# A change to a kernel

A Trainium2 kernel in Tile. Each change is traced through the code before it is run; then its result is given, and at the end why.

## The inputs

From the reference program:

~~~python
kernel_name = 'mk_conv_attn_hybrid_d4_conv_nchw96_8ba86c'
~~~

The reference program's inputs, by name, type and shape:

~~~text
x: float32 [4, 96, 64, 64]
L0_conv_ln_g: float32 [2, 96]
L0_conv_ln_b: float32 [2, 96]
L0_conv_in_w: float32 [2, 96, 384]
L0_conv_conv_w: float32 [2, 192, 4]
L0_conv_conv_b: float32 [2, 192]
L0_conv_xproj_w: float32 [2, 192, 38]
L0_conv_dt_w: float32 [2, 6, 192]
L0_conv_dt_b: float32 [2, 192]
L0_conv_A_log: float32 [2, 192, 16]
L0_conv_Dp: float32 [2, 192]
L0_conv_out_w: float32 [2, 192, 96]
L0_conv_gp_w: float32 [96, 96]
L0_conv_gp_b: float32 [96]
L0_conv_fus_w: float32 [96, 192]
L0_conv_fus_b: float32 [96]
L0_conv_bn_g: float32 [96]
L0_conv_bn_b: float32 [96]
L1_conv_conv_w: float32 [96, 1, 7, 7]
L1_conv_conv_b: float32 [96]
L1_conv_ln_g: float32 [96]
L1_conv_ln_b: float32 [96]
L1_conv_w1: float32 [96, 384]
L1_conv_b1: float32 [384]
L1_conv_w2: float32 [384, 96]
L1_conv_b2: float32 [96]
L1_conv_layer_scale: float32 [96, 1, 1]
L2_attn_Wqkv: float32 [96, 288]
L2_attn_bqkv: float32 [288]
L2_attn_Wff: float32 [96, 96]
L2_attn_bff: float32 [96]
L2_ffn_W1: float32 [384, 96]
L2_ffn_b1: float32 [384]
L2_ffn_W2: float32 [96, 384]
L2_ffn_b2: float32 [96]
L3_attn_w1: float32 [192, 96]
L3_attn_bn1_gamma: float32 [192]
L3_attn_bn1_beta: float32 [192]
L3_attn_bn1_mean: float32 [192]
L3_attn_bn1_var: float32 [192]
L3_attn_r: float32 [192, 192]
L3_attn_i: float32 [192, 192]
L3_attn_rb: float32 [192]
L3_attn_ib: float32 [192]
L3_attn_w2: float32 [96, 192]
L3_attn_bn2_gamma: float32 [96]
L3_attn_bn2_beta: float32 [96]
L3_attn_bn2_mean: float32 [96]
L3_attn_bn2_var: float32 [96]
L3_ffn_W1: float32 [384, 96]
L3_ffn_b1: float32 [384]
L3_ffn_W2: float32 [96, 384]
L3_ffn_b2: float32 [96]
~~~

## The kernel

This version passes the check below. Parts that the changes do not touch are left out, as marked.

~~~python
from contextlib import ExitStack
import numpy as np
import concourse.bass as bass
import concourse.tile as tile
from concourse import mybir
from concourse.masks import make_identity
F32 = mybir.dt.float32
F16 = mybir.dt.float16
F8 = mybir.dt.float8e5
BF16 = mybir.dt.bfloat16
AF = mybir.ActivationFunctionType
ALU = mybir.AluOpType
PSUM = bass.MemoryType.PSUM
DRAM = bass.MemoryType.DRAM
B, C, HW, L = 4, 96, 64, 4096
NT = B * L
T = 1024
NSC = L // T
MB = 512
EPS = 1e-5
DIN, NST, DTR = 192, 16, 6
HID = 384
# ... lines 23 to 26 left out
for _name, _w in (
    [(f"{k}{i}", w) for i in range(2) for k, w in (("ln_g", 1), ("ln_b", 1))]
    + [("gp_b", 1), ("fus_b", 1), ("bn_g", 1), ("bn_b", 1)]
    + [("c_b", 1), ("c_ln_g", 1), ("c_ln_b", 1), ("c_b2", 1), ("c_ls", 1)]
    + [("bff", 1), ("f2_b2", 1), ("f3_b2", 1), ("g2", 1), ("be2", 1), ("m2", 1), ("v2", 1)]
):
    V96[_name] = (_n, _w)
    _n += _w
# ... lines 35 to 41 stand in the diff
class Net:
    def __init__(self, tc, ins, out):
        self.tc, self.nc, self.ins, self.out = tc, tc.nc, ins, out
    def v(self, name, j=0, w=1):
        a = V96[name][0] + j
        return self.vec[:, a : a + w]
    def v128(self, name, j=0, w=1):
        a = V128[name][0] + j
        return self.vec128[:, a : a + w]
    def rsqrt(self, pool, src, name):
        nc = self.nc
        p, n = src.shape
# ... lines 54 to 57 left out
    def consts(self, ctx):
        tc, nc, ins = self.tc, self.nc, self.ins
        pool = ctx.enter_context(tc.tile_pool(name="const", bufs=1))
# ... lines 61 to 69 left out
        self.ident = pool.tile([128, 128], F32, name="ident")
        make_identity(nc, self.ident)
        self.center = pool.tile([C, C], F32, name="center")
        nc.vector.tensor_scalar_add(self.center, self.ident[:C, :C], -1.0 / C)
# ... lines 74 to 76 left out
    def layer0(self, dram, scratch):
        tc, nc, ins = self.tc, self.nc, self.ins
        x_in = ins["x"]
        with ExitStack() as ctx:
# ... lines 81 to 87 stand in the diff
                t = pool.tile(shape, dtype, name=name)
                nc.sync.dma_start(t, ins[name])
                return t
            def small(rows, cols):
                return psum.tile([128, MB], F32, name="w_ps", tag="ps")[:rows, :cols]
            w_x = cp.tile([C + 1, 2, 4, DIN], F32, name="w_x")
# ... lines 94 to 107 stand in the diff
            fbias = cp.tile([C, B], F32, name="fbias")
            pooled = cp.tile([C, B * NSC], F32, name="pooled")
            with tc.tile_pool(name="l0s", bufs=1) as wk:
                in_w = load(wk, "in_w", [C, 2, HID])
                nc.scalar.activation(nega, self.v128("A", 0, 48), AF.Exp)
                nc.vector.tensor_scalar_mul(nega, nega, -1.0)
                row = load(wk, "conv_rows", [1, 2 * 4 * DIN])
                one = wk.tile([1, C + 1], F32, name="one")
                nc.vector.memset(one, 1.0)
                rows = wk.tile([C + 1, 2 * 4 * DIN], F32, name="conv_taps")
                for a in range(0, 2 * 4 * DIN, MB):
                    ps = small(C + 1, MB)
                    nc.tensor.matmul(ps, one, row[:, a : a + MB], start=True, stop=True)
                    nc.scalar.copy(rows[:, a : a + MB], ps)
                rows = rows.rearrange("p (i k d) -> p i k d", i=2, k=4)
                bias = wk.tile([C + 1, 2, DIN], F32, name="conv_bias")
                nc.sync.dma_start(bias[C:], ins["conv_bias"])
                aug = wk.tile([C, C + 1], F32, name="aug")
                for i in range(2):
                    nc.vector.tensor_scalar_mul(aug[:, :C], self.ident[:C, :C], self.v(f"ln_g{i}"))
                    nc.vector.tensor_copy(aug[:, C:], self.v(f"ln_b{i}"))
                    ps = small(C + 1, HID)
                    nc.tensor.matmul(ps, aug, in_w[:, i], start=True, stop=True)
                    for k in range(4):
# ... lines 132 to 146 stand in the diff
            n = cp.tile([C + 1, T + 3], F32, name="n")
            nc.vector.memset(n[C:], 1.0)
            dbl = cp.tile([97 + DTR, T], F32, name="dbl")
            nc.vector.memset(dbl[C:], 1.0)
            r3s = [cp.tile([C, T], BF16, name=f"r3{k}") for k in range(2)]
            for r3 in r3s:
                nc.vector.memset(r3, 0.0)
            xd = dram.tile([C, B, T], F32, name="xd")
            halves = [slice(a, a + MB) for a in range(0, T, MB)]
            AHEAD = 3
            def tile_ps(rows=C):
                return psum.tile([128, MB], F32, name="ps", tag="ps")[:rows]
            def mm(ps, w, rhs, start=True, stop=True, shift=0, **kw):
# ... lines 160 to 190 stand in the diff
                for b in range(B):
                    for s in range(NSC):
                        xt = wk.tile([128, T + 1], F32, name="gp_x", tag="hs", bufs=9)[:C, :T]
                        nc.sync.dma_start(xt, x_in[b, :, s * T : (s + 1) * T])
# ... lines 195 to 197 left out
                pool4 = cp.tile([C, B], F32, name="pool4")
# ... lines 199 to 201 left out
                gp = cp.tile([C, B], F32, name="gp")
# ... lines 203 to 205 left out
                nc.tensor.matmul(ps, fus[:, 1, :], gp, start=True, stop=True)
# ... lines 207 to 212 left out
            def first_stage(k):
                b, s, i = items[k]
                m = made[k]
                steps = {}
                def at_slot(t):
                    def keep(f):
                        steps.setdefault(t - 24, []).append(f)
                    return keep
                @at_slot(-10)
# ... lines 222 to 227 left out
                @at_slot(-6)
                def _():
                    m["ps"] = [tile_ps(), tile_ps()]
                    for at, ps in zip(halves, m["ps"]):
                        nc.tensor.matmul(ps, self.center, m["xn"][:, at], start=True, stop=True)
                @at_slot(-5)
                def _():
                    m["sq"] = wk.tile([C, T], F32, name="sq", tag="sq")
                    for at, ps in zip(halves, m["ps"]):
                        nc.scalar.activation(m["sq"][:, at], ps, AF.Square)
                        nc.scalar.copy(n[:C, 3 + at.start : 3 + at.stop], ps)
                @at_slot(-4)
                def _():
                    m["ps"] = [tile_ps(), tile_ps()]
                    for at, ps in zip(halves, m["ps"]):
                        nc.tensor.matmul(ps, self.ones, m["sq"][:, at], start=True, stop=True)
                @at_slot(-3)
# ... lines 245 to 248 left out
                @at_slot(-2)
                def _():
                    for at, ps in zip(halves, m["ps"]):
                        x = n[:C, 3 + at.start : 3 + at.stop]
# ... lines 253 to 287 stand in the diff
                        nc.scalar.copy(dbl[:nb, at], ps[:nb])
                    cd = m["cd"] = dram.tile([2 * NST, T], F32, name="cd", tag="cd", bufs=2)
                    nc.sync.dma_start(cd, dbl[: 2 * NST])
                def less(r):
                    for at, ps in zip(halves, m["ps"]):
                        nc.tensor.matmul(ps[:C], part[:, r], r3[:, at], start=False, stop=True, skip_group_check=True)
                def next_part(r):
                    rows = slice(32 * r + 32, 32 * r + 64)
# ... lines 296 to 350 stand in the diff
                for s4 in range(4):
                    nc.sync.dma_start(
                        t[32 * s4 : 32 * s4 + 32], made["cd"][row + s4 : row + s4 + 1].to_broadcast([32, T])
# ... lines 354 to 380 stand in the diff
                mm(x, sel_b[:, order[t][1], :], made[k]["r3"])
                u = psum_x.tile([128, T], F32, name="u", tag="xu")
                return x, u
            def exp(m):
                k, t = divmod(m, NTL)
                h, g, j = order[t]
                col = items[k][2] * 24 + column(t)
# ... lines 388 to 391 left out
                made[k]["da", t] = da
                nc.scalar.activation(da, made[k]["dd", h, j], AF.Exp, scale=nega[:, col : col + 1])
            def times_b(m):
                k, t = divmod(m, NTL)
                h, g, j = order[t]
                u = made[k]["u", t] = wk.tile([128, T], F32, name="up", tag="up", bufs=2)
                nc.gpsimd.tensor_mul(u, made[k]["ud", h, j], made[k]["brep", g])
            def scan(m, x, u):
                k, t = divmod(m, NTL)
                b, s, i = items[k]
                h, g, j = order[t]
                if on_pool(m):
                    u = made[k].pop(("u", t))
                else:
                    nc.vector.tensor_mul(u, made[k]["ud", h, j], x)
                hs = made[k]["hs", t] = wk.tile([128, T + 1], F32, name="hs", tag="hs", bufs=9)
                col = column(t)
                st = state[:, b, i, col : col + 1]
                nc.vector.tensor_tensor_scan(hs[:, 1:], made[k].pop(("da", t)), u, 0.0 if s == 0 else st, ALU.mult, ALU.add)
            def times_c(m):
                k, t = divmod(m, NTL)
                hs = made[k]["hs", t]
                nc.gpsimd.tensor_mul(hs[:, :T], hs[:, 1:], made[k]["crep", order[t][1]])
            def keep_state(m):
                k, t = divmod(m, NTL)
                b, s, i = items[k]
# ... lines 418 to 456 stand in the diff
                        nc.scalar.activation(o[:, at], ps, AF.Identity, bias=fbias[:, b : b + 1])
# ... lines 458 to 481 stand in the diff
                    if 1 <= m <= last:
# ... lines 483 to 512 stand in the diff
            r = self.rsqrt(cp, mv[:, 1:2], "bn_r")
            nc.vector.tensor_mul(self.osc, r, self.v("bn_g"))
            nc.vector.tensor_mul(r, mv[:, 0:1], self.osc)
            nc.vector.tensor_sub(self.osh, self.v("bn_b"), r)
    def consts2(self, wk, small):
        tc, nc, ins = self.tc, self.nc, self.ins
        pool = self.pool2
        def load(name, shape, dtype=F32):
            t = pool.tile(shape, dtype, name=name)
            nc.sync.dma_start(t, ins[name])
            return t
        self.c_w1 = load("c_w1", [C, HID])
        self.c_w2 = load("c_w2", [128, 3, C])
        self.c_b1 = pool.tile([128, 3], F32, name="c_b1s")
        ps = small(128, 4)
# ... lines 528 to 531 left out
        nc.vector.tensor_add(self.c_b1, self.v128("c_b1", 0, 3), ps[:, :3])
# ... lines 533 to 539 left out
        self.wkv = load("wkv", [C + 1, 2 * C])
        self.wqt = load("wqt", [C, C + 1])
        self.wff = load("wff", [C, C])
        self.mask = load("mask", [C, C])
        self.ffn = {}
        for k in ("f2", "f3"):
            a = wk.tile([C, HID], F32, name="w1raw", tag="raww1")
            nc.sync.dma_start(a, ins[f"{k}_w1"])
            w1 = pool.tile([C, HID], F8, name=f"{k}w1q")
            nc.vector.tensor_copy(w1, a, saturate=False)
# ... lines 550 to 555 left out
            for b, src in ((b1, self.v128(f"{k}_b1", 0, 3)), (b2, self.v(f"{k}_b2"))):
                q = wk.tile(list(b.shape), F8, name="bq", tag=f"bq{b.shape[0]}{k}")
                nc.vector.tensor_copy(q, src, saturate=False)
                nc.vector.tensor_copy(b, q)
            self.ffn[k] = (w1, w2, b1, b2)
        self.a_w1 = load("a_w1", [C + 1, NF])
        rows = wk.tile([C + 1, 4, NF], F32, name="bn1_rows")
        nc.sync.dma_start(rows, ins["bn1_rows"].partition_broadcast(C + 1))
        s1 = wk.tile([C + 1, NF], F32, name="bn1_s")
        nc.scalar.activation(s1, rows[:, 3, :], AF.Sqrt, bias=self.eps[: C + 1])
        nc.vector.reciprocal(s1, s1)
        nc.vector.tensor_mul(s1, s1, rows[:, 0, :])
        nc.vector.tensor_mul(self.a_w1[:C], self.a_w1[:C], s1[:C])
        shift = wk.tile([C + 1, NF], F32, name="bn1_b")
        nc.vector.tensor_mul(shift, s1, rows[:, 2, :])
        nc.vector.tensor_sub(self.a_w1[C:], rows[C:, 1, :], shift[C:])
# ... lines 572 to 590 left out
    def layer1(self, scratch, t):
# ... lines 592 to 595 left out
        with ExitStack() as ctx:
# ... lines 597 to 599 left out
            with (
                tc.manual_schedule(engines=engines),
                tc.tile_pool(name="l1a", bufs=1) as wk,
                tc.tile_pool(name="l1ap", bufs=1, space=PSUM) as psum,
            ):
                for at in (slice(0, 2), slice(NR + 2, NR + 4)):
                    nc.gpsimd.memset(xt[:, :, :, at], 0.0)
                def tokens(b, s):
# ... lines 608 to 635 left out
                def load(g):
                    w = wk.tile([128, GC, 4, 128], F32, name="band", tag="band", bufs=3)
                    nc.sync.dma_start(w, ins["band"][g])
                    return w
# ... lines 640 to 669 left out
            psum = ctx.enter_context(tc.tile_pool(name="l1p", bufs=1, space=PSUM))
            acc, sq, xc, g = {}, {}, {}, {}
# ... lines 672 to 678 left out
            def centered(i):
# ... lines 680 to 683 left out
                xc[i] = wk.tile([C, MB], F32, name="xc", tag="xc", bufs=9)
# ... lines 685 to 699 left out
            def out(i):
                ps = psum.tile([C, MB], F32, name="m_ps", tag="m")
                for m in range(3):
                    nc.tensor.matmul(ps, self.c_w2[:, m, :], g[i][:, m, :], start=m == 0, stop=m == 2)
                g.pop(i)
                td = t[:, i * MB : (i + 1) * MB]
                nc.vector.scalar_tensor_tensor(td, ps, self.c_b2, td, ALU.add, ALU.add)
# ... lines 707 to 727 left out
    def norm_steps(self, t, wk, psum):
        nc = self.nc
        xc, sq, rs = {}, {}, {}
        def center(i):
            a = i * MB % NT
            xc[i] = psum.tile([C, MB], F32, name="xc_ps", tag="xc", bufs=3)
# ... lines 734 to 745 left out
    def layer2(self, t, h3):
# ... lines 747 to 750 left out
        with ExitStack() as ctx:
            wk = ctx.enter_context(tc.tile_pool(name="l2w", bufs=1))
            psum = ctx.enter_context(tc.tile_pool(name="l2p", bufs=1, space=PSUM))
# ... lines 754 to 758 left out
            hs = []
# ... lines 760 to 808 left out
            def out(i):
                ps = psum.tile([C, MB], F32, name="o_ps", tag="o")
                nc.tensor.matmul(ps, g[i // NB], block(i), start=True, stop=True)
                td = t[:, i * MB : (i + 1) * MB]
                nc.vector.scalar_tensor_tensor(td, ps, self.v("bff"), td, ALU.add, ALU.add)
# ... lines 814 to 846 left out
    def ffn_steps(self, k, t, wk, psum, tags, out=None):
        nc = self.nc
        w1, w2, b1, b2 = self.ffn[k]
# ... lines 850 to 879 left out
    def qffn(self, t, k, out):
# ... lines 881 to 883 left out
        with ExitStack() as ctx:
            wk = ctx.enter_context(tc.tile_pool(name=f"{k}w", bufs=2))
            psum = ctx.enter_context(tc.tile_pool(name=f"{k}p", bufs=1, space=PSUM))
# ... lines 887 to 901 left out
    def fourier(self, dram, t, h):
# ... lines 903 to 906 left out
        its = [(u, g) for u in range(len(units)) for g in range(0, CG, G)]
        with ExitStack() as ctx:
# ... lines 909 to 930 left out
            def norm(b):
# ... lines 932 to 934 left out
                order = steps[:1]
# ... lines 936 to 938 left out
            def w1(b, n):
# ... lines 940 to 1034 left out
            def over_k1(u, n, kept):
# ... lines 1036 to 1041 left out
                nc.scalar.copy(kept[u, n], ps.rearrange("p n a -> p (n a)"))
# ... lines 1043 to 1053 left out
            with tc.manual_schedule(engines=engines):
                for n in range(0, N2, 2):
                    w1(0, n)
                kept = {}
                for j in range(len(its) + 12):
                    main, fill = [], []
                    ub, k = divmod(j - 2 * PER, PER)
                    if j < len(its):
                        main.append(lambda j=j: over_n1(j))
                    blocks = [(ub, n) for n in (8 * k, 8 * k + 4)] if 0 <= ub < len(units) else []
                    if 2 <= j < len(its) + 2:
                        main.append(lambda j=j: fold(j - 2))
                    if blocks:
                        main.append(lambda: over_k1(*blocks[0], kept))
                    if 1 <= j < len(its) + 1:
                        main.append(lambda j=j: over_n2(j - 1))
                    if blocks:
                        main.append(lambda: (w2(*blocks[0], kept), over_k1(*blocks[1], kept)))
                    if 3 <= j < len(its) + 3:
                        main.append(lambda j=j: over_k2(j - 3))
                    if blocks:
                        main.append(lambda: w2(*blocks[1], kept))
                    u, k = divmod(j, PER)
                    if (j - 7) % PER == 0 and 0 <= (j - 7) // PER < len(units):
                        fill.append(lambda j=j: row64((j - 7) // PER))
                    if u + 2 < len(units):
# ... lines 1080 to 1083 left out
                        else:
                            fill += [lambda b=b, n=n: w1(b, n) for n in range(8 * k, 8 * k + 8, 2)]
# ... lines 1086 to 1092 left out
def build(tc, ins, out):
    net = Net(tc, ins, out)
    with ExitStack() as ctx:
        dram = ctx.enter_context(tc.tile_pool(name="dram", bufs=1, space=DRAM))
        scratch = dram.tile([C, NT], F32, name="scratch")
        net.consts(ctx)
        net.layer0(dram, scratch)
        net.pool2 = ctx.enter_context(tc.tile_pool(name="const2", bufs=1))
        tp = ctx.enter_context(tc.tile_pool(name="t", bufs=1))
        t = tp.tile([C, NT], F32, name="t")
        net.layer1(scratch, t)
        with tc.tile_pool(name="h3", bufs=1) as hp:
            h = hp.tile([C + 1, L], F32, name="h")
            net.layer2(t, h)
# ... lines 1107 to 1113 stand in the diff
    sel_b = np.stack([(k[:, None] % 32 == 4 * g + p[None] // 32) for g in range(4)], 1)
    sel_r = (p[:, None] % 32 == p[None, :32]).astype(f32)
    part = np.zeros((C, 2, C))
    for r in range(2):
        for q in range(r + 1, 3):
            part[32 * r : 32 * r + 32, r, 32 * q : 32 * q + 32] = -np.eye(32)
    mask = ((k[:, None] // 16 == k[None] // 16) * 0.25).astype(f32)
    a, k1 = np.arange(N1), np.arange(65)
    th = 2 * np.pi * np.outer(a, k1) / N1
    dft1 = np.concatenate([np.cos(th), -np.sin(th)], 1) / 64
    th = 2 * np.pi * np.outer(np.repeat(np.arange(N2), 4), k1) / L
    tre, tim = np.cos(th), -np.sin(th)
    twid = np.stack([np.concatenate([tre, tre], 1), np.concatenate([tim, -tim], 1)], 1)
    m = np.arange(N2)
    th = 2 * np.pi * np.outer(m, m) / N2
    eye = np.eye(4)
    bc, bs = np.kron(np.cos(th), eye), np.kron(np.sin(th), eye)
    dft2 = np.concatenate([-bs, bc, bs], 1)
    th = np.pi * np.outer(2 * m + 1, m) / N2
    dft64 = np.stack([np.kron(np.cos(th), eye), np.kron(-np.sin(th), eye)], 1)
    k1 = np.arange(64)
    tok = 32 * a[None] + m[:, None]
    th = 2 * np.pi * (k1[:, None, None] * tok[None] % L) / L
    idft = np.concatenate([np.cos(th), -np.sin(th)], 0) / 64
    idft[64] = (1 - 2 * (a % 2)) / 64
    idft[[0, 64]] /= 2
    return {
        "sel_b": sel_b.astype(f32),
        "part": part.astype(f32),
        "sel_r": sel_r,
# ... lines 1144 to 1150 left out
def _bands(w):
    y, x = np.meshgrid(np.arange(2), np.arange(HW), indexing="ij")
    y, x = y.reshape(-1), x.reshape(-1)
    dx = x[:, None] - x[None] + 3
    bands = np.zeros((C, 4, 128, 128), np.float32)
    for k, pairs in enumerate(((-1,), (0,), (1,), (-2, 2))):
        for j in pairs:
            dy = 2 * j + y[:, None] - y[None] + 3
            p, q = np.nonzero((dy >= 0) & (dy < 7) & (dx >= 0) & (dx < 7))
            bands[:, k, p, q] = w[:, dy[p, q], dx[p, q]]
    return bands.reshape(C // 4, 4, 4, 128, 128).transpose(0, 3, 1, 2, 4)
def _lay_out(i):
    f = {k: np.asarray(v) for k, v in i.items()}
    m = {k[8:]: v for k, v in f.items() if k.startswith("L0_conv_")}
    c = {k[8:]: v for k, v in f.items() if k.startswith("L1_conv_")}
    a = {k[8:]: v for k, v in f.items() if k.startswith("L3_attn_")}
# ... lines 1167 to 1170 left out
        v96[k] = m[k]
    v96 |= {"c_b": c["conv_b"], "c_ln_g": c["ln_g"], "c_ln_b": c["ln_b"], "c_b2": c["b2"], "c_ls": c["layer_scale"]}
    v96 |= {"bff": f["L2_attn_bff"], "f2_b2": f["L2_ffn_b2"], "f3_b2": f["L3_ffn_b2"]}
    v96 |= {"g2": a["bn2_gamma"], "be2": a["bn2_beta"], "m2": a["bn2_mean"], "v2": a["bn2_var"]}
# ... lines 1175 to 1181 stand in the diff
        v128[k] = np.tile(v.reshape(48, 4).T, (32, 1))
    vec128 = np.concatenate([v128[k].reshape(128, w) for k, (_, w) in V128.items()], 1)
    xp = m["xproj_w"]
    xp = np.concatenate([xp[..., DTR:]] * 3 + [xp[..., :DTR]], -1)
    fus = m["fus_w"].reshape(C, 2, C)
    wqkv, bqkv = f["L2_attn_Wqkv"], f["L2_attn_bqkv"]
    aug = np.concatenate([wqkv, bqkv[None]], 0)
    arrays = {
        "x": f["x"].reshape(B, C, L),
        "vec96": vec96,
        "vec128": vec128,
        "in_w": m["in_w"].transpose(1, 0, 2),
# ... lines 1194 to 1200 stand in the diff
        "gpw": m["gp_w"].T,
        "band": _bands(c["conv_w"].reshape(C, 7, 7)),
        "c_w1": c["w1"],
        "c_w2": c["w2"].reshape(3, 128, C).transpose(1, 0, 2),
        "ls_row": c["layer_scale"].reshape(1, C),
# ... lines 1206 to 1208 left out
        "bn1_rows": np.stack([a["bn1_gamma"], a["bn1_beta"], a["bn1_mean"], a["bn1_var"]])[None],
        "a_w1": np.concatenate([a["w1"].T, np.zeros((1, NF), np.float32)], 0),
        "a_w2": a["w2"],
    }
    for k in ("f2", "f3"):
        w = f"L{k[1]}_ffn_"
        arrays[f"{k}_w1"] = f[w + "W1"].T
        arrays[f"{k}_w2"] = f[w + "W2"].reshape(C, 3, 128).transpose(2, 1, 0)
    arrays |= _constants()
    return {k: np.ascontiguousarray(v) for k, v in arrays.items()}
def kernel(**inputs):
# ... lines 1220 to 1223 left out
    ins = {
        k: nc.dram_tensor(f"in_{k}", v.shape, mybir.dt.from_np(v.dtype), kind="ExternalInput").ap()
        for k, v in arrays.items()
# ... lines 1227 to 1230 left out
    r = run_bass_kernel_spmd(nc, [{f"in_{k}": v for k, v in arrays.items()}], core_ids=[0])
    return np.asarray(r.results[0]["out"]).reshape(B, C, HW, HW)
~~~

## The check

Each version is built for the chip and then run in the instruction-level simulator with its race detector on. The run must end, and the outputs must be finite and agree with the reference within bounds. A version can fail by a data race, a semaphore race, a deadlock, NaN or inf, wrong values, a read of memory that it has not written, or a refusal by the build. The simulator fills memory that was never written with NaN and refuses most reads of bytes that still belong to an earlier tile. Tile gives a tile its slot at its first write; tiles of one tag take their slots in the order in which the code first writes them, while other ready work may be reordered; a deadlock over slots is found when the kernel is built.

## Change 1, to the kernel above

~~~diff
--- before.py
+++ after.py
@@ -35,7 +35,7 @@
 NV96 = _n
 V128 = {}
 _n = 0
-for _name, _w in [("A", 48), ("Dp", 4), ("c_b1", 3), ("f2_b1", 3), ("f3_b1", 3), ("id", 48), ("rd", 48), ("rb", 48), ("ib", 48)]:
+for _name, _w in [("A", 48), ("Dp", 6), ("c_b1", 3), ("f2_b1", 3), ("f3_b1", 3), ("id", 48), ("rd", 48), ("rb", 48), ("ib", 48)]:
     V128[_name] = (_n, _w)
     _n += _w
 NV128 = _n
@@ -81,7 +81,7 @@
             cp = ctx.enter_context(tc.tile_pool(name="l0c", bufs=1))
             psum = ctx.enter_context(tc.tile_pool(name="l0p", bufs=2, space=PSUM))
             psum_x = ctx.enter_context(tc.tile_pool(name="l0x", bufs=2, space=PSUM))
-            psum_y = ctx.enter_context(tc.tile_pool(name="l0y", bufs=1, space=PSUM))
+            psum_y = ctx.enter_context(tc.tile_pool(name="l0y", bufs=2, space=PSUM))
             exp_ln = lambda: tc.keep_in_program_order(nc.scalar.preload_act_table_set(ACT_EXP_LN))
             exp_ln()
             def load(pool, name, shape, dtype=F32):
@@ -94,14 +94,14 @@
             w_z = cp.tile([C + 1, 2, DIN], F32, name="w_z")
             sel_b = cp.tile([C, 4, 128], BF16, name="sel_bq")
             part = cp.tile([C, 2, C], BF16, name="partq")
-            fo = cp.tile([128, 2, C], F32, name="fo")
-            dp = cp.tile([128, 2, 2, 128], F32, name="dp")
+            fo = cp.tile([128, 3, C], F32, name="fo")
+            dp = cp.tile([128, 2, 3, 128], F32, name="dp")
             sel_r = load(cp, "sel_r", [128, 32])
-            xproj = load(cp, "xproj", [128, 2, 2, 3 * 2 * NST + DTR])
+            xproj = load(cp, "xproj", [128, 3, 2, 3 * 2 * NST + DTR])
             dtw = cp.tile([97 + DTR, 2, DIN], F32, name="dtw")
             nc.vector.memset(dtw[:C], 0.0)
             nc.sync.dma_start(dtw[C:], ins["dtw"])
-            out_w = load(cp, "out_w", [128, 2, C])
+            out_w = load(cp, "out_w", [128, 3, C])
             fus = load(cp, "fus", [C, 2, C])
             gpw = load(cp, "gpw", [C, C])
             nega = cp.tile([128, 48], F32, name="nega")
@@ -132,15 +132,15 @@
                         nc.vector.tensor_mul(w_x[:, i, k], ps[:, :DIN], rows[:, i, k])
                     nc.vector.tensor_add(w_x[C:, i, 3], w_x[C:, i, 3], bias[C:, i])
                     nc.vector.tensor_copy(w_z[:, i], ps[:, DIN:])
-                    for h in range(2):
-                        nc.vector.tensor_scalar_mul(dp[:, i, h], self.ident, self.v128("Dp", 2 * i + h))
+                    for p in range(3):
+                        nc.vector.tensor_scalar_mul(dp[:, i, p], self.ident, self.v128("Dp", 3 * i + p))
                 nc.vector.tensor_copy(sel_b, load(wk, "sel_b", [C, 4, 128]))
                 nc.vector.tensor_copy(part, load(wk, "part", [C, 2, C]))
-                owt = load(wk, "out_wt", [C, 2 * 128])
-                for h in range(2):
+                owt = load(wk, "out_wt", [C, 3 * 128])
+                for p in range(3):
                     ps = small(128, C)
-                    nc.tensor.matmul(ps, owt[:, 128 * h : 128 * h + 128], fus[:, 0, :], start=True, stop=True)
-                    nc.vector.tensor_copy(fo[:, h, :], ps)
+                    nc.tensor.matmul(ps, owt[:, 128 * p : 128 * p + 128], fus[:, 0, :], start=True, stop=True)
+                    nc.vector.tensor_copy(fo[:, p, :], ps)
             wk = ctx.enter_context(tc.tile_pool(name="l0w", bufs=1))
             halo = cp.tile([C + 1, B, 2, 3], F32, name="halo")
             state = cp.tile([128, B, 2, 24], F32, name="state")
@@ -160,31 +160,24 @@
                 for at in halves:
                     at_in = slice(at.start + shift, at.stop + shift)
                     nc.tensor.matmul(ps[:, at], w, rhs[:, at_in], start=start, stop=stop, **kw)
-            place = [slice(a, a + MB) for a in range(0, T + MB, MB)]
-            parts = [[(slice(0, 128), at, slice(0, 128))] for at in halves]
-            parts.append([(slice(128, DIN), at, slice(64 * q, 64 * q + 64)) for q, at in enumerate(halves)])
-            def spread(w, rhs, shift, h):
-                out = []
-                for unit in parts[2 * h : 2 * h + 2]:
-                    ps = tile_ps(128)
-                    for cols, at, rows in unit:
-                        tokens = rhs[:, at.start + shift : at.stop + shift]
-                        nc.tensor.matmul(ps[rows], w[:, cols], tokens, start=True, stop=True, skip_group_check=True)
-                    out.append(ps)
-                return out
-            def mm_parts(ps, w0, w1, x, at, start=True):
-                q = slice(64 * (at.start // MB), 64 * (at.start // MB) + 64)
-                nc.tensor.matmul(ps, w0, x[:, at], start=start, stop=False)
-                nc.tensor.matmul(ps, w1[q], x[q, T:], start=False, stop=True)
-            def to_dram(x, name):
-                if x.shape[-1] == T:
-                    d = dram.tile([128, T], F32, name=name, tag=name, bufs=2)
-                    nc.sync.dma_start(d, x)
-                else:
-                    d = dram.tile([64, T], F32, name=name, tag=name, bufs=2)
-                    for q, at in enumerate(halves):
-                        nc.sync.dma_start(d[:, at], x[64 * q : 64 * q + 64])
-                return d
+            both = [(at, slice(64 * q, 64 * q + 64)) for q, at in enumerate(halves)]
+            def spread(ws, rhs, p):
+                ps = tile_ps(128)
+                for k, (w, shift) in enumerate(ws):
+                    for at, rows in both:
+                        nc.tensor.matmul(
+                            ps[rows],
+                            w[:, 64 * p : 64 * p + 64],
+                            rhs[:, at.start + shift : at.stop + shift],
+                            start=k == 0,
+                            stop=k == len(ws) - 1,
+                            skip_group_check=True,
+                        )
+                return ps
+            def join(pss, w, x, start=True):
+                for p in range(3):
+                    for ps, (at, rows) in zip(pss, both):
+                        nc.tensor.matmul(ps, w[rows, p], x[rows, p], start=start and p == 0, stop=p == 2)
             def exp_set():
                 nc.scalar.preload_act_table_set(ACT_EXP_LN)
             def global_pool():
@@ -253,35 +246,26 @@
                         nc.vector.tensor_mul(x, x, ps)
                     if s < NSC - 1:
                         nc.gpsimd.tensor_copy(halo[:, b, i], n[:, T:])
-                def conv(unit):
-                    ps = m["xc", unit] = tile_ps(128)
-                    for k in range(4):
-                        for cols, at, rows in parts[unit]:
-                            nc.tensor.matmul(
-                                ps[rows],
-                                w_x[:, i, k, cols],
-                                n[:, at.start + k : at.stop + k],
-                                start=k == 0,
-                                stop=k == 3,
-                                skip_group_check=True,
-                            )
-                for unit in range(3):
-                    at_slot(unit - 1)(lambda unit=unit: conv(unit))
-                    if unit == 0:
-                        at_slot(0)(lambda: m.update(xc=wk.tile([128, T + MB], F32, name="xc", tag="xc", bufs=2)))
-                    at_slot(unit)(lambda unit=unit: nc.scalar.copy(m["xc"][:, place[unit]], m["xc", unit]))
+                def parts_of(name, ws, rhs, slots, bufs):
+                    def into(p, ps):
+                        if p == 0:
+                            m[name] = wk.tile([128, 3, MB], F32, name=name, tag=name, bufs=bufs)
+                        nc.scalar.copy(m[name][:, p], ps)
+                    for p, (t, out) in enumerate(slots):
+                        at_slot(t)(lambda p=p: m.update({(name, p): spread(ws, rhs, p)}))
+                        at_slot(out)(lambda p=p: into(p, m[name, p]))
+                parts_of("xc", [(w_x[:, i, k], k) for k in range(4)], n, ((-1, 0), (0, 1), (2, 3)), 2)
                 @at_slot(3)
                 def _():
                     nc.scalar.activation(m["xc"], m["xc"], AF.Silu)
                     exp_set()
                 nb = 6 * NST + DTR
                 r3 = m["r3"] = r3s[k % 2]
-                @at_slot(6)
+                @at_slot(5)
                 def _():
                     m["ps"] = [tile_ps(128), tile_ps(128)]
-                    for at, ps in zip(halves, m["ps"]):
-                        mm_parts(ps[:nb], xproj[:, 0, i], xproj[:, 1, i], m["xc"], at)
-                @at_slot(7)
+                    join([ps[:nb] for ps in m["ps"]], xproj[:, :, i], m["xc"])
+                @at_slot(6)
                 def _():
                     for at, ps in zip(halves, m["ps"]):
                         nc.scalar.copy(r3[:32, at], ps[:32])
@@ -296,55 +280,42 @@
                     for at, ps in zip(halves, m["ps"]):
                         nc.scalar.copy(r3[rows, at], ps[rows])
                 for r in range(2):
-                    at_slot(8 + 2 * r)(lambda r=r: less(r))
-                    at_slot(9 + 2 * r)(lambda r=r: next_part(r))
-                def dt(h):
-                    m["ps"] = spread(dtw[:, i], dbl, 0, h)
-                def out(name, h):
-                    if h == 0:
-                        m[name] = wk.tile([128, T + MB], F32, name=name, tag=name, bufs=1 if name == "delta" else 2)
-                    for to, ps in zip(place[2 * h : 2 * h + 2], m["ps"]):
-                        nc.scalar.copy(m[name][:, to], ps)
-                at_slot(12)(lambda: dt(0))
-                at_slot(13)(lambda: out("delta", 0))
-                at_slot(13)(lambda: dt(1))
-                at_slot(14)(lambda: out("delta", 1))
-                @at_slot(15)
+                    at_slot(7 + 2 * r)(lambda r=r: less(r))
+                    at_slot(8 + 2 * r)(lambda r=r: next_part(r))
+                parts_of("delta", [(dtw[:, i], 0)], dbl, ((10, 11), (10, 11), (11, 12)), 1)
+                @at_slot(12)
                 def _():
                     nc.scalar.activation(m["delta"], m["delta"], AF.Softplus)
                     exp_set()
-                def z_in(h):
-                    m["ps"] = spread(w_z[:, i], n, 3, h)
-                at_slot(15)(lambda: z_in(0))
-                at_slot(16)(lambda: out("z", 0))
-                at_slot(16)(lambda: z_in(1))
-                at_slot(17)(lambda: out("z", 1))
-                @at_slot(16)
+                parts_of("z", [(w_z[:, i], 3)], n, ((16, 17), (16, 17), (17, 18)), 2)
+                @at_slot(13)
                 def _():
-                    m["dd"], m["ud"] = [], []
-                    for h in range(2):
-                        m["dd"].append(to_dram(m["delta"][:, T * h : T + MB * h], f"dd{h}"))
-                def du(h):
-                    to = slice(T * h, T + MB * h)
-                    u = wk.tile([128, T], F32, name="du", tag="du")[:, : T - MB * h]
-                    nc.gpsimd.tensor_mul(u, m["delta"][:, to], m["xc"][:, to])
-                    m["ud"].append(to_dram(u, f"ud{h}"))
-                at_slot(17)(lambda: du(0))
-                at_slot(21)(lambda: du(1))
+                    m["dd"] = dram.tile([DIN, T], F32, name="dd", tag="dd", bufs=2)
+                    for at, rows in both:
+                        nc.sync.dma_start(m["dd"].rearrange("(p c) t -> c p t", p=3)[:, :, at], m["delta"][rows])
+                def du(p, n):
+                    if p == 0:
+                        m["ud"] = dram.tile([DIN, T], F32, name="ud", tag="ud", bufs=2)
+                    of = slice(p, p + n)
+                    u = wk.tile([128, 2, MB], F32, name="du", tag="du")[:, :n]
+                    nc.gpsimd.tensor_mul(u, m["delta"][:, of], m["xc"][:, of])
+                    to = m["ud"].rearrange("(p c) t -> c p t", p=3)[:, of]
+                    for at, rows in both:
+                        nc.sync.dma_start(to[:, :, at], u[rows])
+                at_slot(14)(lambda: du(0, 1))
+                at_slot(20)(lambda: du(1, 2))
                 @at_slot(19)
                 def _():
                     nc.scalar.activation(m["z"], m["z"], AF.Silu)
                     exp_set()
-                for j in range(4):
-                    at_slot((19, 19, 20, 21)[j])(lambda j=j: load_d(m, "dd", 0, j))
-                    at_slot((19, 20, 22, 23)[j])(lambda j=j: load_d(m, "ud", 0, j))
-                for g, t in ((0, 20), (1, 22), (2, 25), (3, 27)):
+                for p in range(3):
+                    for j in range(2):
+                        at_slot((16, 24, 32)[p] + j)(lambda p=p, j=j: load_d(m, "dd", p, j))
+                        at_slot((18, 26, 34)[p] + j)(lambda p=p, j=j: load_d(m, "ud", p, j))
+                for g, t in ((0, 10), (1, 21), (3, 23), (2, 25)):
                     at_slot(t)(lambda g=g: load_c(m, g))
-                at_slot(18)(lambda: load_b(m, 2))
-                at_slot(22)(lambda: load_b(m, 3))
-                for j in range(2):
-                    at_slot((33, 34)[j])(lambda j=j: load_d(m, "dd", 1, j))
-                    at_slot((34, 36)[j])(lambda j=j: load_d(m, "ud", 1, j))
+                at_slot(12)(lambda: load_b(m, 3))
+                at_slot(15)(lambda: load_b(m, 2))
                 return steps
             def load_s(made, name, row, bufs):
                 t = wk.tile([128, T], F32, name=name, tag=name, bufs=bufs)
@@ -354,27 +325,28 @@
                     )
                 return t
             def load_c(made, g):
-                made["crep", g] = load_s(made, "crep", NST + 4 * g, 4)
+                made["crep", g] = load_s(made, "crep", NST + 4 * g, 5)
             def load_b(made, g):
-                made["brep", g] = load_s(made, f"brep{g}", 4 * g, 1)
-            def load_d(made, k, h, j):
-                t = wk.tile([128, T], F32, name=f"{k}b", tag=f"{k}b", bufs=5)
+                made["brep", g] = load_s(made, f"brep{g}", 4 * g, g - 1)
+            def load_d(made, k, p, j):
+                t = wk.tile([128, T], F32, name=f"{k}b", tag=f"{k}b", bufs=4)
+                row = 64 * p + 32 * j
                 for s4 in range(4):
-                    nc.sync.dma_start(t[32 * s4 : 32 * s4 + 32], made[k][h][32 * j : 32 * j + 32])
-                made[k, h, j] = t
+                    nc.sync.dma_start(t[32 * s4 : 32 * s4 + 32], made[k][row : row + 32])
+                made[k, p, j] = t
             items = [(b, s, i) for s in range(NSC) for i in range(2) for b in range(B)]
             made = [{} for _ in items]
-            order = [(0, g, j) for g in (0, 2, 1, 3) for j in range(4)]
-            order = order[:4] + order[4:6] + order[8:12] + order[12:14] + order[6:8] + order[14:16]
-            order += [(1, g, j) for g in (0, 1) for j in range(2)] + [(1, 3, 0), (1, 2, 0), (1, 2, 1), (1, 3, 1)]
-            pool_tiles = (4, 5, 10, 11, 14, 15, 20, 23)
+            eight = [(0, 0), (0, 1), (3, 0), (1, 1), (1, 0), (3, 1), (2, 0), (2, 1)]
+            order = [(p, g, j) for p in range(3) for g, j in eight]
+            pool_tiles = (2, 5, 7, 10, 13, 15, 18, 21)
+            group_starts = (0, 3, 6, 8, 11, 14, 16, 19, 22)
             NTL = len(order)
             last = len(items) * NTL
             def on_pool(m):
                 return m % NTL in pool_tiles
             def column(t):
                 h, g, j = order[t]
-                return (h * 4 + j) * 4 + g
+                return (h * 2 + j) * 4 + g
             def rep(m):
                 k, t = divmod(m, NTL)
                 x = psum_x.tile([128, T], F32, name="rep", tag="xu")
@@ -418,39 +390,37 @@
                 col = column(t)
                 if s < NSC - 1:
                     nc.scalar.copy(state[:, b, i, col : col + 1], made[k]["hs", t][:, T:])
-            def start_y(k, h):
-                y = made[k]["y"] = psum_y.tile([128, T], F32, name="y", tag="y")[:, : T - MB * h]
-                for at in place[: 2 - h]:
-                    rhs = made[k]["xc"][:, T * h + at.start : T * h + at.stop]
-                    nc.tensor.matmul(y[:, at], dp[:, items[k][2], h], rhs, start=True, stop=True)
-            def sum_y(k, ts, q):
-                for t in ts:
-                    h, g, j = order[t]
-                    nc.tensor.matmul(
-                        made[k]["y"][64 * q + 32 * j : 64 * q + 32 * j + 32] if h else made[k]["y"][32 * j : 32 * j + 32, halves[q]],
-                        sel_r,
-                        made[k]["hs", t][:, halves[q]],
-                        start=False,
-                        stop=True,
-                        skip_group_check=True,
-                    )
-            def gate(k, h):
-                z = made[k]["z"][:, T * h : T + MB * h]
-                nc.vector.tensor_mul(z, made[k]["y"], z)
+            def start_y(k, p):
+                y = made[k]["y", p] = psum_y.tile([128, MB], F32, name="y", tag="y")
+                nc.tensor.matmul(y, dp[:, items[k][2], p], made[k]["xc"][:, p], start=True, stop=True)
+            def sum_y(k, t0):
+                for q, at in enumerate(halves):
+                    for t in (t0, t0 + 1):
+                        p, g, j = order[t]
+                        row = 64 * q + 32 * j
+                        nc.tensor.matmul(
+                            made[k]["y", p][row : row + 32],
+                            sel_r,
+                            made[k]["hs", t][:, at],
+                            start=False,
+                            stop=True,
+                            skip_group_check=True,
+                        )
+            def gate(k, p):
+                z = made[k]["z"][:, p]
+                nc.vector.tensor_mul(z, made[k]["y", p], z)
             def project(k):
                 b, s, i = items[k]
-                x, z = made[k]["x"], made[k]["z"]
-                for at in halves:
-                    ps = made[k]["out", at.start] = tile_ps()
-                    nc.tensor.matmul(ps, fus[:, 0] if i else self.ident[:C, :C], x[:, at], start=True, stop=False)
-                    w = fo if i else out_w
-                    mm_parts(ps, w[:, 0], w[:, 1], z, at, start=False)
+                pss = made[k]["out"] = [tile_ps(), tile_ps()]
+                for at, ps in zip(halves, pss):
+                    w = fus[:, 0] if i else self.ident[:C, :C]
+                    nc.tensor.matmul(ps, w, made[k]["x"][:, at], start=True, stop=False)
+                join(pss, fo if i else out_w, made[k]["z"], start=False)
             def finish(k):
                 b, s, i = items[k]
                 o = wk.tile([C, T], F32, name="o", tag="sq")
                 a = b * L + s * T
-                for at in halves:
-                    ps = made[k]["out", at.start]
+                for at, ps in zip(halves, made[k]["out"]):
                     if i == 0:
                         nc.scalar.copy(o[:, at], ps)
                     else:
@@ -458,24 +428,20 @@
                         nc.vector.bn_stats(self.stats[:, (a + at.start) // MB, :], o[:, at])
                 nc.sync.dma_start(scratch[:, a : a + T] if i else xd[:, b], o)
                 made[k].clear()
-            b_slots = {1: 4, 2: 5, 6: 10, 8: 11, 11: 14, 12: 15, 15: 20, 19: 23}
-            sums = {5: [((0, 1, 2, 3), 0)], 7: [((0, 1, 2, 3), 1)], 9: [((4, 5, 6, 7), 0)], 10: [((4, 5, 6, 7), 1)]}
-            sums |= {13: [((8, 10, 9, 11), 0)], 14: [((8, 10, 9, 11), 1)], 17: [((12, 14, 13, 15), 0)]}
-            sums |= {18: [((12, 14, 13, 15), 1)], 22: [((16, 17), 0), ((16, 17), 1), ((18, 19), 0), ((18, 19), 1)]}
-            sums |= {25: [((20, 23), 0), ((20, 23), 1), ((21, 22), 0), ((21, 22), 1)]}
+            b_slots = {2: 5, 4: 7, 7: 10, 9: 13, 12: 15, 15: 18, 18: 21, 23: NTL + 2}
             engines = {mybir.EngineType.PE, mybir.EngineType.DVE, mybir.EngineType.Activation, mybir.EngineType.Pool}
             with tc.manual_schedule(engines=engines):
                 gp = global_pool()
                 stages = [first_stage(k) for k in range(len(items))]
                 first = min(stages[0])
-                for m in range(first, last + 8):
+                for m in range(first, last + 17):
                     k, t = divmod(m, NTL)
                     if 0 <= m < last:
                         scan(m, *xu)
                     if 0 <= m + 1 < last:
                         if on_pool(m + 1):
                             exp(m + 1)
-                        elif (t + 1) % NTL in (0, 6, 12, 16, 18, 21):
+                        elif (t + 1) % NTL in group_starts:
                             xu = rep(m + 1)
                     if 0 <= m + AHEAD < last and not on_pool(m + AHEAD):
                         exp(m + AHEAD)
@@ -483,30 +449,27 @@
                         times_c(m - 1)
                     if 3 <= m < last + 3:
                         keep_state(m - 3)
-                    if 0 <= m < last and t in b_slots:
+                    if -1 <= m and t in b_slots and m - t + b_slots[t] < last:
                         times_b(m - t + b_slots[t])
                     for k0 in range(max(k - 1, 0), min(k + 1, len(items))):
                         at = m - NTL * k0
-                        if at == 3:
-                            start_y(k0, 0)
-                        if at == 20:
-                            start_y(k0, 1)
-                        for ts, q in sums.get(at, ()):
-                            sum_y(k0, ts, q)
-                        if at == 19:
-                            gate(k0, 0)
-                        if at == 25:
+                        for p in range(3):
+                            if at == 8 * p + 3:
+                                start_y(k0, p)
+                            if at - 8 * p in (4, 6, 8, 10):
+                                sum_y(k0, at - 4)
+                            if at == 8 * p + 11:
+                                gate(k0, p)
+                        if at == 34:
                             made[k0]["x"] = load_x(*items[k0])
-                        if at == 26:
-                            gate(k0, 1)
-                        if at == 28:
+                        if at == 39:
                             project(k0)
-                        if at == 29:
+                        if at == 40:
                             finish(k0)
                     for k0 in range(max(k - 1, 0), min(k + 3, len(items))):
                         for f in stages[k0].get(m - NTL * k0, ()):
                             f()
-                    if m in (-20, -17, -14, -11, 3, 5):
+                    if m in (-20, -17, -14, -11, 13, 14):
                         next(gp)
             mv = cp.tile([C, 2], F32, name="mv")
             nc.vector.bn_aggr(mv, self.stats)
@@ -1107,7 +1070,7 @@
             net.fourier(dram, t, h)
         net.qffn(t, "f3", out)
 def _parts(a):
-    return np.stack([a[:128], np.concatenate([a[128:]] * 2)], 1)
+    return np.concatenate([np.moveaxis(a.reshape(3, 64, *a.shape[1:]), 0, 1)] * 2)
 def _constants():
     f32 = np.float32
     p, k = np.arange(128), np.arange(C)
@@ -1175,7 +1138,7 @@
     vec96 = np.concatenate([v96[k].reshape(C, w) for k, (_, w) in V96.items()], 1)
     v128 = {}
     v128["A"] = m["A_log"].reshape(2, 6, 32, 4, 4).transpose(4, 2, 0, 1, 3).reshape(128, 48)
-    v128["Dp"] = _parts(m["Dp"].T).transpose(0, 2, 1).reshape(128, 4)
+    v128["Dp"] = _parts(m["Dp"].T).transpose(0, 2, 1).reshape(128, 6)
     for k, v in (("c_b1", c["b1"]), ("f2_b1", f["L2_ffn_b1"]), ("f3_b1", f["L3_ffn_b1"])):
         v128[k] = v.reshape(3, 128).T
     for k, v in (("rd", np.diagonal(a["r"])), ("id", np.diagonal(a["i"])), ("rb", a["rb"]), ("ib", a["ib"])):
@@ -1194,7 +1157,7 @@
         "xproj": _parts(xp.transpose(1, 0, 2)),
         "dtw": np.concatenate([m["dt_w"].transpose(1, 0, 2), m["dt_b"][None]], 0),
         "out_w": _parts(m["out_w"][0]),
-        "out_wt": np.concatenate([m["out_w"][1].T, m["out_w"][1, 128:].T], 1),
+        "out_wt": _parts(m["out_w"][1]).transpose(2, 1, 0).reshape(C, 3 * 128),
         "conv_rows": m["conv_w"].transpose(0, 2, 1).reshape(1, -1),
         "conv_bias": m["conv_b"].reshape(1, 2, DIN),
         "fus": fus.transpose(2, 1, 0),
~~~

### Trace

1. The hunks, in order.
 - V128 "Dp" goes from 4 to 6 columns. `psum_y` goes to bufs=2.
 - `fo`, `dp`, `xproj` and `out_w` gain a part dim of 3. The `dp` and `fo` setup loops follow, with `out_wt` at 3*128.
 - `spread`/`join` replace `parts`, `mm_parts` and `to_dram`.
 - Conv, delta and z go through `parts_of`, with tiles [128, 3, MB].
 - `dd`/`ud` become one [192, T] DRAM tile each. `du` is split 1+2.
 - `crep` has 5 bufs, `brep2`/`brep3` have 1/2, and `ddb`/`udb` have 4.
 - `order`, `pool_tiles`, `column`, `group_starts` and `b_slots` are new. `y` is [128, MB] per part.
 - `sum_y`, `gate`, `project` and `finish` change or move, the loop end becomes last+17, and the gp steps move to 13 and 14.
 - Host `_parts`, `Dp` and `out_wt` change.

2. Host layouts. `_parts` turns [192, ...] into [64, 3, ...], stacked twice to [128, 3, ...]: row 64q+c of part p holds channel 64p+c for both q. xproj becomes [128, 3, 2, 102], as its tile. Dp.T [192, 2] gives [128, 3, 2], transposed to [128, 2, 3]; column 3*i+p is what `self.v128("Dp", 3 * i + p)` reads. `out_wt` is [96, 3, 128] flattened, sliced at 128*p, so `fo[:, p]` is 128x96. Shapes agree.

3. `spread`. For part 1, columns 64..127 go to `ps[0:64]` for tokens 0..511 and to `ps[64:128]` for 512..1023. Does the second `start` in one bank wipe the first half's partial sum? The Trainium skill's PSUM page puts the clear at bank x written quadrants; 0-63 and 64-127 are disjoint quadrants, so all four conv taps accumulate correctly. They are also column tiles, which that page allows in one bank together.

4. `join`. `w[rows, p]` and `x[rows, p]` have K=64 at partitions 0 or 64. Is one bank written by two row tiles at once, which the PSUM page warns collides? `zip(pss, both)` pairs pss[0] only with rows 0-63 and pss[1] only with rows 64-127, in separate banks. In `project` the preceding K=96 matmul overlaps row groups with each later half, and matmuls start and complete in program order. `start=start and p == 0` gives one start for xproj, and none after the residual matmul in `project`.

5. PSUM banks: "ps" 2x1, "xu" 2x2, "y" 2x1 make 8, the full count. Do y's two slots suffice? start_y is at 3, 11, 19 and gate at 11, 19, 27; in iteration 11, p=0's gate precedes p=1's start. At 27 gate(2) of k-1 precedes start_y(0) of k. At most two are live.

6. Tag "ps", slots mod 24. The two centre tiles sit at 18-19 and the next two at 20-22. Conv is 23→0, 0→1, 2→3, and xproj 5→10. At slot 10 `next_part(1)` (8+2*1) is registered before `parts_of("delta", ...)`, so its reads precede the two delta spreads. At 11, into(0) and into(1) precede spread(2), and the last is freed at 12. gp takes 13 and 14, `project` 15 with `finish` at 16 ahead of the stages, z 16→17 and 17→18. At 18 the older item runs first, so its z copy precedes the next item's centre tiles. Every allocation follows enough releases.

7. SBUF lifetimes. xc: slot 0 to start_y(2) at at=19, slot 43; the item two later allocates at slot 48, so two suffice. delta: 11 to du at 20, next at 35. z: 17 to `project` at slot 63, the second-next at 65. n: read by z at 17 from column 3 on, columns that the next item rewrites at its -5, which is 19. r3: last rep at at=21, rewritten at 30. Nothing is overwritten early.

8. The new order against B and C. Pool tiles 2, 5, 7 are (3,0), (3,1), (2,1); 10, 13, 15, 18, 21 repeat them, so only brep2 and brep3 are needed. b_slots covers all eight; 23 maps to 26, the next item's tile 2, and m=-1 gives tile 2 of item 0. `up` with 2 bufs: at 9 tiles 10 and 13 are live, at 12 tiles 13 and 15; no third. brep2 reloads at 15, after its last Pool use (tile 15, at 12). Tile 23 is (2,1) yet not a Pool tile: does it have an x? group_starts has 22, also g=2, so `xu` from rep(22) serves it. The pairs 0/1, 3/4, 8/9, 11/12, 16/17, 19/20 likewise share g; 6 and 14 have their own.

9. `load_d` with 4 bufs. dd loads land at -8,-7; 0,1; 8,9; then 16,17. Part 0's last exp (Pool tile 7) is at 6, before 8; part 1's (tile 15) at 14, before 16; part 2's at 20, before 24. ud lands at -6,-5; 2,3; 10,11; last reads at 6, 14, 23 precede reuse at 10, 18, 26. First reads: times_b(10) at 7 after the load at 2; exp(8) at 5 after 0. All are written under ("dd"/"ud", p, j).

10. DRAM. dd is written at slot 13, read 16-33; ud rows 0-63 at 14, read from 18; rows 64-191 at 20, read from 26. "(p c) t -> c p t" puts part p, channel c at row 64p+c, as `row = 64 * p + 32 * j` expects. Two bufs: next writes at 37 and 38.

11. crep: g0 at -14, g1 at -3, g3 at -1, g2 at 1. At 10 the fifth is taken by the next g0; at 21 the old g0 is free (tile 17's product at 18). At 23 g1 and at 25 g3 are done. First uses at 1, 4, 3, 7 follow the loads.

12. `sum_y` at 8p+4 takes tiles 8p and 8p+1; `times_c` of 8p+1 was issued at 8p+2. hs with 9 bufs is reused nine tiles later, after reads ending at t+4. Rows 0, 32, 64, 96 with M=32 are legal column positions, and start_y's `start=True` set the bits over the bank. Row 64q+32j matches z's layout. `column` (h*2+j)*4+g keeps the six 32-channel blocks of A.

13. Ends: `finish` of the last item is at last+16, inside `range(first, last + 17)`. fbias is ready at 14, first used at m=136. `made[k].clear()` at 40 follows the last stage at at=11.

14. SBUF space: fo +384, dp +1024, xproj +816, out_w +384, vec128 +8, crep +4096, brep3 +4096, ddb/udb -8192: about +2.6 KB. The tags of da and load_x and several constants are left out, so no total can be formed. The order of the da writes keeps at most three live, as with the old pairs.

15. Forecast: no fault is found. The riskiest access is the delta spread taking the ps slots at slot 10, closed by the registration of `at_slot(8 + 2 * r)` ahead of `parts_of("delta", ...)`. The residual doubt is the unseen SBUF total. A pass is expected.

Verdict before the run: it passes the check (chance of passing: 83 in 100).

### Result

The version passed the check. It also gave the right result on a Trainium2 chip.

## Why change 1 passed

A near version deadlocked:

~~~text
DeadlockException: Deadlock detected!
Tile ps_1228 (needed by I-1229, InstMatmult from kernel.py::168) is waiting for a slot of tag 'ps' (without tag= or offset=, a tile's tag is its name) of pool 'l0p' (bufs=2); all of that tag's slots are held by ps_1203, ps_1206.
Tile z_1225 (needed by I-1226, InstTensorCopy from kernel.py::253) is waiting for a slot of tag 'z' (without tag= or offset=, a tile's tag is its name) of pool 'l0w' (bufs=2); all of that tag's slots are held by z_358, z_735.
[cut]
~~~

From that version to this one:

~~~diff
--- before.py
+++ after.py
@@ -288,5 +288,5 @@
                     nc.scalar.activation(m["delta"], m["delta"], AF.Softplus)
                     exp_set()
-                parts_of("z", [(w_z[:, i], 3)], n, ((13, 14), (13, 14), (14, 15)), 2)
+                parts_of("z", [(w_z[:, i], 3)], n, ((16, 17), (16, 17), (17, 18)), 2)
                 @at_slot(13)
                 def _():
@@ -470,5 +470,5 @@
                         for f in stages[k0].get(m - NTL * k0, ()):
                             f()
-                    if m in (-20, -17, -14, -11, 16, 17):
+                    if m in (-20, -17, -14, -11, 13, 14):
                         next(gp)
             mv = cp.tile([C, 2], F32, name="mv")
~~~

The deciding place is tag "z" with two slots. A stage at slot t of item k runs at m = 24k + t - 24, and z's last reader is `project(k0)` at `at == 39`.

- **This version.** `parts_of("z", ..., ((16, 17), (16, 17), (17, 18)), 2)` first writes item 2's z at slot 17, m = 41. `project(0)` is issued at m = 39, so its slot is given back first.
- **Near version.** `((13, 14), (13, 14), (14, 15))` puts that first write at m = 38, one iteration before `project(0)`.

The message fits. `z_1225`, the third z, waits while `z_358` and `z_735`, likely those of items 0 and 1, hold both slots. `ps_1203` and `ps_1206` are likely the spreads of parts 0 and 1, which the blocked z copies must drain. `ps_1228`, at the matmul in `spread`, is likely part 2. `project(0)` stands behind that matmul in PE's kept order, so z is never freed.

The deciding rule comes from the code and the message: under `manual_schedule`, the read that frees a slot must not stand, on its engine, behind work that waits for the first write that needs that slot. The near version gave no program; this one passed the simulator and a separate chip run.

The trace in hindsight. Step 7 decided it: "z: 17 to `project` at slot 63, the second-next at 65" recounts as 39 + 24 = 63 and 17 + 48 = 65. With the near version's first copy at 14 the second-next would fall at 62, before 63. Step 15 named the delta spread as riskiest; the margin the near run shows breaking is z's, which step 7 had closed.

Step 6's use of "ps" by `global_pool` and the slots of `da` in step 14 rest partly on left-out lines; the build settles both, and the open SBUF total.

To carry over. When stages of a hand-ordered pipeline move, compare for each tag whose tiles are last read in the order of their first writes the iteration of the last read of the tile `bufs` tiles back in that tag with the first write of the new one. Then check whether the blocked write also holds PSUM slots that stand ahead of that read on its engine.
